# A change to a kernel

A Trainium2 kernel in raw Bass. Each change is traced through the code before it is run; then its result is given, and at the end why.

## The inputs

The reference program's inputs, by name, type and shape:

~~~text
L0_attn_x: float32 [4, 512, 512]
L0_attn_wq: float32 [2048, 512]
L0_attn_wk: float32 [512, 512]
L0_attn_wv: float32 [512, 512]
L0_attn_wo: float32 [512, 2048]
L0_attn_q_norm_w: float32 [2048]
L0_attn_k_norm_w: float32 [512]
L0_ffn_gate_w: float32 [1408, 512]
L0_ffn_up_w: float32 [1408, 512]
L0_ffn_down_w: float32 [512, 1408]
L0_ffn_gate_s: float32 [1408]
L0_ffn_up_s: float32 [1408]
L0_ffn_down_s: float32 [512]
~~~

## The kernel

This version passes the check below. Parts that the changes do not touch are left out, as marked.

~~~python
from contextlib import ExitStack
import concourse.bass as bass
import numpy as np
from concourse import mybir
F32 = mybir.dt.float32
F32R = mybir.dt.float32r
F16 = mybir.dt.float16
ACT = mybir.ActivationFunctionType
ALU = mybir.AluOpType
P = 128
B, T, D = 4, 512, 512
H, G, HD = 32, 8, 64
REP = H // G
WINDOW = 256
INTER = 1408
KC = D // P
TT = T // P
QC, KVC = H * HD // P, G * HD // P
WQKV = (H + 2 * G) * HD
NB = WINDOW // P + 1
WIN = NB * P
IC = INTER // P
RMS_EPS, LN_EPS = 1e-6, 1e-5
BIG = 1e30
VSCALE = 1024.0
NGEMM = QC + KVC + TT
NSQ = QC + KVC - 2
QK_RING = 4
LATE = 14
WBLOCKS = WQKV // T
UNITS = 2 * TT * REP
LAG = TT + 1
STEP = 6
START = 2
RING = 4
PIECE = 3
DMA = 16
RATIO = 2.0 ** (-8.0 / H)
TINY = 1e-30
CONSTANTS = 6
def projection_schedule():
    order, norms, late = [], iter(range(LATE)), iter(range(LATE, QC + KVC))
    for n in range(NGEMM):
        order.append(("gemm", n))
        order += [("late norm", f) for _, f in zip(range(2), late)]
        if n == QC + 1:
            order.append(("root", 0))
        if n > QC:
            order += [("norm", f) for _, f in zip(range(2), norms)]
        if n == QC + KVC + 1:
            order.append(("root", 1))
    return order
def feed_forward_pieces():
    return [(kind, c, min(PIECE, IC - c)) for c in range(0, IC, PIECE) for kind in ("gate", "up", "down")]
SCHEDULE = projection_schedule()
PIECES = feed_forward_pieces()
def attention_loops(eng, attend):
    attend(0)
    with eng.Fori(1, LAG) as n:
        attend(n)
    attend(LAG, 0)
    with eng.Fori(1, TT) as i:
        attend(LAG + i, i)
    with eng.Fori(0, TT) as i:
        attend(LAG + TT + i, TT + i)
    with eng.Fori(0, TT - 1) as i:
        attend(LAG + 2 * TT + i, 2 * TT + i)
def at_least(eng, sem, value):
    if isinstance(value, int) and value <= 0:
        return
    eng.wait_ge(sem, value)
def part_products(a_hi, a_lo, b_hi, b_lo):
    return ((a_hi, b_hi), (a_lo, b_hi), (a_hi, b_lo))
def window(i):
    first = max(0, i - NB + 1)
    return first, i - first + 1, (first - i + NB - 1) * P
def qk_stores(b, f):
    return DMA * ((QC + KVC) // QK_RING * b + f // QK_RING)
def sandwich_layer(nc, x, wqT, wkT, wvT, woT, q_norm, k_norm, gateT, upT, downT, gate_s, up_s, down_s, out):
# ... lines 80 to 82 left out
    q_scr = nc.dram_tensor("q_scr", [B * H, HD, 2, T], F32, kind="Internal").ap()
    k_scr = nc.dram_tensor("k_scr", [B * G, HD, 2, T], F32, kind="Internal").ap()
    v_scr = nc.dram_tensor("v_scr", [B * G, P, TT, 2 * HD], F16, kind="Internal").ap()
    o_scr = nc.dram_tensor("o_scr", [B * TT, TT, P, 2 * REP * HD], F32, kind="Internal").ap()
    vn_scr = nc.dram_tensor("vn_scr", [P, G * HD], F32, kind="Internal").ap()
    z_scr = nc.dram_tensor("z_scr", [B * TT, P, D], F32, kind="Internal").ap()
    with ExitStack() as ctx:
        def sb(scope, name, shape, dt=F32):
            return scope.enter_context(nc.sbuf_tensor(name, shape, dt))
        def sem(name):
            return ctx.enter_context(nc.semaphore(name))
        def sems(names):
            return [sem(name) for name in names.split()]
        bank = [ctx.enter_context(nc.psum_tensor(f"bank{i}", [P, 512], F32)) for i in range(8)]
        ident = sb(ctx, "ident", [P, P])
# ... lines 98 to 105 left out
        warm = sb(ctx, "warm", [P, 1])
        dist = sb(ctx, "dist", [P, WIN])
        slopes = sb(ctx, "slopes", [P, H + 4 * REP])
        early = ctx.enter_context(ExitStack())
        bias = sb(early, "bias", [P, 2, REP, WIN])
        with ExitStack() as s1:
            w_hi = sb(s1, "w_hi", [P, KC, WQKV], F32R)
            w_lo = sb(s1, "w_lo", [P, KC, WQKV], F32R)
            xT_hi = sb(s1, "xT_hi", [P, KC, T], F32R)
            xT_lo = sb(s1, "xT_lo", [P, KC, T], F32R)
            x_in = sb(s1, "x_in", [P, TT, D])
            raw = sb(s1, "raw", [P, QC + KVC, T])
            square = sb(s1, "square", [P, 2, T])
            sum_sq = sb(s1, "sum_sq", [P, 2, T])
            inv_rms = sb(s1, "inv_rms", [P, 2, T])
            v_out = sb(s1, "v_out", [P, 2, G, 2, HD], F16)
            qn_raw = sb(s1, "qn_raw", [P, QC])
            norm_w = sb(s1, "norm_w", [P, QC + KVC])
            with ExitStack() as before_norms:
                w_stage = sb(before_norms, "w_stage", [P, 2, KC, T])
            qk = sb(s1, "qk", [P, QK_RING, 2, T], F32R)
        with ExitStack() as s2:
            wo_hi = sb(s2, "wo_hi", [P, QC, D], F32R)
            wo_lo = sb(s2, "wo_lo", [P, QC, D], F32R)
            wo_stage = sb(s2, "wo_stage", [P, TT, D])
            q_st = sb(s2, "q_st", [P, 2, REP, T], F32R)
            k_st = sb(s2, "k_st", [P, 2, 2, T], F32R)
            v_st = sb(s2, "v_st", [P, 2, TT, 2 * HD], F16)
            v_norm = sb(s2, "v_norm", [P, G + 2, HD])
            u_sb = sb(s2, "u_sb", [P, RING, WIN])
            low = sb(s2, "low", [P, RING])
            p_sb = sb(s2, "p_sb", [P, RING, WIN])
            pT_hi = sb(s2, "pT_hi", [P, RING, WIN], F16)
            pT_lo = sb(s2, "pT_lo", [P, RING, WIN], F16)
            p_sum = sb(s2, "p_sum", [P, TT, REP])
            inv_sum = sb(s2, "inv_sum", [P, 2, REP])
            o_low = sb(s2, "o_low", [P, REP, HD])
            o_raw = sb(s2, "o_raw", [P, 2, REP, HD])
            o_mid = sb(s2, "o_mid", [P, REP, HD])
            o_out = sb(s2, "o_out", [P, 2, REP, HD])
            o_in = sb(s2, "o_in", [P, TT, 2 * REP * HD])
            oT_hi = sb(s2, "oT_hi", [P, 2, 4, P], F32R)
            oT_lo = sb(s2, "oT_lo", [P, 2, 4, P], F32R)
            x_res = sb(s2, "x_res", [P, D])
            y_n = sb(s2, "y_n", [P, D])
            z_out = sb(s2, "z_out", [P, D])
        early.close()
        with ExitStack() as s4:
# ... lines 154 to 175 left out
        ln_stats, ln_moments, ln_var, ln_rstd, ln_done = sems("ln_stats ln_moments ln_var ln_rstd ln_done")
        xT_psum, xT_hi_ready, xT_ready, gemm_done = sems("xT_psum xT_hi_ready xT_ready gemm_done")
        raw_ready, sq_ready, acc_ready, ssq_psum, root_ready, inv_ready = sems(
            "raw_ready sq_ready acc_ready ssq_psum root_ready inv_ready")
        scaled, qk_hi_ready, qk_ready, v_hi_ready, v_ready = sems("scaled qk_hi_ready qk_ready v_hi_ready v_ready")
# ... lines 181 to 208 left out
        def hold(eng):
            eng.sem_inc(held, 1)
        @block.sync
        def _(sp):
            w_src = [wqT[:, T * j:T * j + T] for j in range(H * HD // T)] + [wkT, wvT]
            def load_weights(j):
                at_least(sp, w_ready, j - 1)
                sp.dma_start(w_stage[:, j % 2], w_src[j].rearrange("(k p) n -> p k n", p=P)).then_inc(w_loaded[j % 2], DMA)
            sp.dma_start(x_in[:], x_t[0]).then_inc(x_loaded, DMA)
            load_weights(0)
            sp.dma_start(qn_raw[:], q_norm).then_inc(norm_loaded, DMA)
# ... lines 220 to 222 left out
            def project(b, last=False):
                if not last:
                    sp.wait_ge(xT_psum, KC * b + KC)
                    sp.dma_start(x_in[:], x_t[bass.ds(b + 1, 1)].rearrange("a p i d -> p (a i) d")).then_inc(x_loaded, DMA)
                for kind, n in SCHEDULE:
                    if kind == "gemm" and n == QC + 1 and isinstance(b, int) and b == 0:
                        sp.wait_ge(v_norm_ready, 1)
                        sp.dma_start(vn_scr, raw[:, QC + KVC - 1]).then_inc(vn_stored, DMA)
                    if kind == "gemm" and n >= QC + KVC:
                        i = n - QC - KVC
                        sp.wait_ge(v_ready, TT * b + i + 1)
                        sp.dma_start(v_scr[bass.ds(b * G, G), :, i].rearrange("g p n -> p g n"),
                                     v_out[:, i % 2].rearrange("p g t d -> p g (t d)")).then_inc(v_stored[i % 2], DMA)
                    if kind == "root" and n == 0 and last:
                        stage1_stored(b)
                        sp.wait_ge(vn_stored, DMA)
                    if kind == "norm":
                        store_qk(b, n)
                    if kind == "late norm" and not (isinstance(b, int) and b == 0):
                        store_qk(b - 1, n)
            def store_qk(b, f):
                sp.wait_ge(qk_ready, (QC + KVC) * b + f + 1)
                scr, head = (q_scr, b * H + 2 * f) if f < QC else (k_scr, b * G + 2 * (f - QC))
                sp.dma_start(scr[bass.ds(head, 2)].rearrange("h d t n -> (h d) t n"),
                             qk[:, f % QK_RING].bitcast(F32)).then_inc(qk_stored[f % QK_RING], DMA)
            def stage1_stored(batches):
                for s in range(QK_RING):
                    sp.wait_ge(qk_stored[s], qk_stores(batches, 0))
                for s in range(2):
                    sp.wait_ge(v_stored[s], DMA * batches * TT // 2)
            project(0)
            with sp.Fori(1, B - 1) as b:
                project(b)
            project(B - 1, last=True)
            def load_heads(n, s):
                at_least(sp, pv_done, UNITS * (n - 1) + UNITS // 2 * (s + 1))
                g = 2 * n + s
                for copy in range(2):
                    sp.dma_start(k_st[copy:P:2, s].bitcast(F32),
                                 k_scr[bass.ds(g, 1)].rearrange("a d t n -> (a d) t n")).then_inc(heads_loaded[s], DMA)
                sp.dma_start(q_st[:, s].bitcast(F32),
                             q_scr[bass.ds(g * REP, REP)].rearrange("h d t n -> (d t) h n")).then_inc(heads_loaded[s], DMA)
                sp.dma_start(v_st[:, s],
                             v_scr[bass.ds(g, 1)].rearrange("a p i n -> (a p) i n")).then_inc(heads_loaded[s], DMA)
            def store_o(n, s, tiles):
                for i in tiles:
                    sp.wait_ge(o_ready, 2 * TT * n + TT * s + i + 1)
                    sp.dma_start(o_scr[bass.ds(n, 1), i, :, s * REP * HD:(s + 1) * REP * HD].rearrange("a p c -> (a p) c"),
                                 o_out[:, i % 2].rearrange("p r d -> p (r d)")).then_inc(o_stored[i % 2], DMA)
            def load_o(b, i):
                at_least(sp, oT_psum, 4 * (TT * b + i))
                sp.dma_start(o_in[:], o_scr[bass.ds(b * TT, TT), bass.ds(i, 1)].rearrange("g a p c -> p (g a) c")).then_inc(tile_loaded, DMA)
            def load_residual(t):
                at_least(sp, z_ready, t)
                sp.dma_start(x_res[:], x_flat[bass.ds(t, 1)].rearrange("a p d -> (a p) d")).then_inc(res1_loaded, DMA)
            def store_z(t):
                sp.wait_ge(z_ready, t + 1)
                sp.dma_start(z_scr[bass.ds(t, 1)].rearrange("a p d -> (a p) d"), z_out[:]).then_inc(z_stored, DMA)
            def load_wo(group):
                at_least(sp, wo_ready, TT * group)
                sp.dma_start(wo_stage[:], woT.rearrange("(g c p) d -> g p c d", g=QC // TT, p=P)[bass.ds(group, 1)]
                             .rearrange("a p c d -> p (a c) d")).then_inc(wo_loaded, DMA)
            def attend(n, tile=None, wo=False):
                load_heads(n, 0)
                if tile is not None:
                    for k in range(2):
                        sp.wait_ge(o_stored[k], DMA * (4 * (n - 1) + 2 - k))
                    hold(sp)
                    load_o(*tile)
                store_o(n - 1, 0, [TT - 1])
                store_o(n - 1, 1, range(TT - 1))
                load_heads(n, 1)
                store_o(n - 1, 1, [TT - 1])
                store_o(n, 0, [0])
                if tile is not None:
                    t = TT * tile[0] + tile[1]
                    if not isinstance(t, int):
                        store_z(t - 1)
                    load_residual(t)
                store_o(n, 0, range(1, TT - 1))
                if wo:
                    load_wo(n)
            sp.wait_ge(gemm_done, NGEMM * B)
            load_heads(0, 0)
            load_heads(0, 1)
            sp.dma_start(v_norm[:, 0:G].rearrange("p g d -> p (g d)"), vn_scr).then_inc(vn_loaded, DMA)
            sp.dma_start(v_norm[:, G:G + 2].rearrange("p g d -> p (g d)"), vn_scr[:, 0:2 * HD]).then_inc(vn_loaded, DMA)
            for f in range(LATE, QC + KVC):
                store_qk(B - 1, f)
            load_wo(0)
            stage1_stored(B)
            store_o(0, 0, range(TT - 1))
            with sp.Fori(1, LAG - 1) as n:
                attend(n, wo=True)
            attend(LAG - 1)
            attend(LAG, (0, 0))
            with sp.Fori(1, TT) as i:
                attend(LAG + i, (0, i))
            with sp.Fori(0, TT) as i:
# ... lines 322 to 337 left out
            def load_z(tile, m, done):
                sp.dma_start(tile[:], z_scr[bass.ds(TT * m, TT)].rearrange("i p d -> p i d")).then_inc(done, DMA)
# ... lines 340 to 366 left out
        def _(pool):
            nc.gpsimd.memset(ident[:], 0.0).then_inc(const_ready, 1)
            nc.gpsimd.memset(ones[:], 1.0).then_inc(const_ready, 1)
            nc.gpsimd.memset(minus_half[:], -0.5).then_inc(const_ready, 1)
# ... lines 371 to 375 left out
            def inverse_root(count, var_ready, value, done):
                pool.wait_ge(var_ready, value)
                nc.gpsimd.tensor_tensor(out=rstd[:, 0:count], in0=var_eps[:, 0:count], in1=minus_half[:, 0:count],
                                        op=ALU.pow).then_inc(done, 1)
            inverse_root(TT, ln_var, 1, ln_rstd)
            nc.gpsimd.iota(dist[:], pattern=[[-1, WIN]], base=WINDOW, channel_multiplier=1,
                           allow_small_or_imprecise_dtypes=True).then_inc(dist_ready, 1)
            for h in range(H + 4 * REP):
                nc.gpsimd.memset(slopes[:, h:h + 1], float(np.float32(RATIO ** (h % H)))).then_inc(dist_ready, 1)
# ... lines 385 to 413 left out
            def split_wo(group, i):
                chunk = bass.ds(TT * group + i, 1)
                pool.wait_ge(wo_loaded, DMA * (group + 1))
                hold(pool)
                nc.gpsimd.tensor_copy(wo_hi[:, chunk], wo_stage[:, i:i + 1]).then_inc(wo_hi_ready, 1)
                pool.wait_ge(wo_hi_ready, TT * group + i + 1)
                hold(pool)
                nc.gpsimd.tensor_tensor(out=wo_lo[:, chunk], in0=wo_stage[:, i:i + 1], in1=wo_hi[:, chunk].bitcast(F32),
                                        op=ALU.subtract).then_inc(wo_ready, 1)
            def add_residual(t):
                pool.wait_ge(y_normed, t + 1)
                pool.wait_ge(res1_loaded, DMA * (t + 1))
                at_least(pool, z_stored, DMA * t)
                nc.gpsimd.tensor_tensor(out=z_out[:], in0=y_n[:], in1=x_res[:], op=ALU.add).then_inc(z_ready, 1)
            def attend(n, q, tile=None, wo=False):
                for i in range(TT // 2, TT):
                    finish_o(n - 1, q - 1, 1, i)
                make_bias(n, q, 1)
                for i in range(TT):
                    finish_o(n, q, 0, i)
                    if wo:
                        split_wo(n - 1, i)
                    if i == 0 and tile is not None and not (isinstance(tile, int) and tile == 0):
                        add_residual(tile - 1)
                make_bias(n + 1, q + 1, 0)
                for i in range(TT // 2):
                    finish_o(n, q, 1, i)
                if tile is not None:
                    inverse_root(1, y_var, tile + 1, y_rstd)
# ... lines 443 to 474 left out
            with pool.Fori(0, B - 1) as m:
                feed_forward(m)
            feed_forward(B - 1, last=True)
        @block.scalar
        def _(act):
            act.wait_ge(const_ready, CONSTANTS)
            nc.scalar.activation(warm[:], ones[:, 0:1], ACT.Sqrt)
            def round_xT(b):
                for kc in range(KC):
                    act.wait_ge(xT_psum, KC * b + kc + 1)
                    nc.scalar.activation(xT_hi[:, kc], bank[4 + kc % 2][:], ACT.Copy).then_inc(xT_hi_ready, 1)
            def square_v():
                act.wait_ge(w_loaded[1], DMA * WBLOCKS // 2)
                for kc in range(KC):
                    nc.scalar.activation(raw[:, QC + kc], w_stage[:, 1, kc], ACT.Square).then_inc(v_squared, 1)
            def norm_of_v():
                act.wait_ge(v_norm_psum, 1)
                nc.scalar.activation(raw[:, QC + KVC - 1], bank[7][:], ACT.Sqrt, scale=VSCALE ** -2,
                                     bias=eps_tiny[:]).then_inc(v_norm_ready, 1)
            def norm(b, f):
                act.wait_ge(scaled, (QC + KVC) * b + f + 1)
                at_least(act, qk_stored[f % QK_RING], qk_stores(b, f))
                nc.scalar.activation(qk[:, f % QK_RING, 0], raw[:, f], ACT.Copy).then_inc(qk_hi_ready, 1)
            def project(b, last=False):
                first = isinstance(b, int) and b == 0
                for kind, n in SCHEDULE:
                    if kind == "norm":
                        norm(b, n)
                    elif kind == "late norm":
                        if not first:
                            norm(b - 1, n)
                    elif kind == "root":
                        act.wait_ge(ssq_psum, 2 * b + n + 1)
                        if first and n == 1:
                            act.wait_ge(v_scaled, 1)
                        nc.scalar.activation(inv_rms[:, n], bank[6 + n][:], ACT.Sqrt, scale=1.0 / (D if n else H * HD),
                                             bias=eps_rms[:]).then_inc(root_ready, 1)
                    elif kind == "gemm" and n < QC + KVC:
                        if first and n == QC - 1:
                            square_v()
                        if first and n == QC:
                            norm_of_v()
                        if first and n == QC + KVC - 1:
                            act.wait_ge(vn_stored, DMA)
                            act.wait_ge(v_inv_ready, 1)
                        act.wait_ge(gemm_done, NGEMM * b + n + 1)
                        at_least(act, qk_ready, (QC + KVC) * (b - 1) + n + 1)
                        nc.scalar.activation(raw[:, n], bank[n % 4][:], ACT.Copy).then_inc(raw_ready, 1)
                        if n in (0, QC):
                            at_least(act, ssq_psum, 2 * (b - 1) + n // QC + 1)
                            dst = sum_sq[:, n // QC]
                        else:
                            m = n - 1 - n // QC
                            at_least(act, acc_ready, NSQ * b + m - 1)
                            dst = square[:, m % 2]
                        nc.scalar.activation(dst, bank[n % 4][:], ACT.Square).then_inc(sq_ready, 1)
                    elif kind == "gemm":
                        i = n - QC - KVC
                        act.wait_ge(gemm_done, NGEMM * b + n + 1)
                        at_least(act, v_stored[i % 2], DMA * (TT // 2 * b + i // 2))
                        nc.scalar.activation(v_out[:, i % 2, :, 0], bank[n % 4][:].rearrange("p (g d) -> p g d", g=G),
                                             ACT.Copy).then_inc(v_hi_ready, 1)
                if not last:
                    round_xT(b + 1)
            round_xT(0)
            project(0)
            with act.Fori(1, B - 1) as b:
                project(b)
            project(B - 1, last=True)
            for f in range(LATE, QC + KVC):
                norm(B - 1, f)
            nc.scalar.activation(warm[:], ones[:, 0:1], ACT.Exp)
            def exps(n, u):
                A, i, r = UNITS * n + u, u // REP % TT, u % REP
                a, w = 2 * TT * n + u // REP, P * window(i)[1]
                act.wait_ge(u_ready, A + 1)
                at_least(act, pT_psum, A - RING + 1)
                if r == 0:
                    at_least(act, inv_sum_ready, a - TT + 1)
                nc.scalar.activation(p_sb[:, u % RING, 0:w], u_sb[:, u % RING, 0:w], ACT.Exp, scale=-1.0,
                                     bias=low[:, u % RING:u % RING + 1],
                                     accum_out=p_sum[:, i, r:r + 1]).then_inc(p_ready, 1)
            def round_pT(n, u):
                A, w = UNITS * n + u, P * window(u // REP % TT)[1]
                act.wait_ge(pT_psum, A + 1)
                at_least(act, pv_done, A - RING + 1)
                nc.scalar.activation(pT_hi[:, u % RING, 0:w], bank[2 + u % 2][:, 0:w], ACT.Copy).then_inc(pT_hi_ready, 1)
            def copy_low(n, u):
                act.wait_ge(pv_done, UNITS * n + u + 1)
                at_least(act, o_raw_ready, 2 * TT * n + u // REP)
                nc.scalar.activation(o_low[:], bank[4 + u // REP % 2][:].rearrange("p (r t d) -> p r t d", r=REP, t=2)[:, :, 1],
                                     ACT.Copy).then_inc(o_low_ready, 1)
            def round_oT(t, m):
                act.wait_ge(oT_psum, 4 * t + m + 1)
                at_least(act, oT_used, 4 * t + m - 1)
                nc.scalar.activation(oT_hi[:, m % 2].rearrange("p c n -> p (c n)"), bank[6][:], ACT.Copy).then_inc(oT_hi_ready, 1)
            def attend(n, tile=None):
                for u in range(UNITS):
                    for lag, work in ((2, round_pT), (0, exps), (5, copy_low)):
                        nn, uu = (n, u - lag) if u >= lag else (n - 1, UNITS + u - lag)
                        if not (isinstance(nn, int) and nn < 0) and (work is not copy_low or uu % REP == REP - 1):
                            work(nn, uu)
                    m, at = divmod(u - START - 1, STEP)
                    if tile is not None and m in range(4) and at == 0:
                        round_oT(tile, m)
            attention_loops(act, attend)
            round_pT(B * TT - 1, UNITS - 2)
            copy_low(B * TT - 1, UNITS - 1 - REP)
            round_pT(B * TT - 1, UNITS - 1)
# ... lines 584 to 588 left out
            def round_zT(m):
                for kc in range(KC):
                    act.wait_ge(zT_psum, KC * m + kc + 1)
                    nc.scalar.activation(zT_hi[:, kc], bank[kc][:], ACT.Copy).then_inc(zT_hi_ready, 1)
            def feed_forward(m, last=False):
                for c in range(IC):
                    C = IC * m + c
                    if isinstance(m, int) and m == 0 and c % PIECE == 0:
                        for j in range(c, c + 3):
                            kind, at, size = PIECES[j]
                            act.wait_ge(f_loaded[j % 2], DMA * (j // 2 + 1))
                            src, hi, _ = piece(j)
                            nc.scalar.activation(hi, src, ACT.Copy).then_inc(f_hi_ready, 1)
                    if isinstance(m, int) and m == 0 and c == 0:
                        act.wait_ge(scales_loaded, 3 * DMA)
# ... lines 604 to 607 left out
                    at_least(act, down_done, C - 1 + (c == 0))
                    nc.scalar.activation(h_hi[:, c % 2], hid[:], ACT.Copy).then_inc(h_hi_ready, 1)
                if not last:
                    round_zT(m + 1)
# ... lines 612 to 617 left out
        def _(dve):
            def layer_stats(k, loaded, value, tiles, stats_ready, moments_ready, var_ready):
                count = len(tiles)
                dve.wait_ge(loaded, value)
                for i, tile in enumerate(tiles):
                    nc.vector.bn_stats(stats[:, i], tile).then_inc(stats_ready, 1)
                for i in range(count):
                    dve.wait_ge(stats_ready, count * k + i + 1)
                    hold(dve)
                    nc.vector.bn_aggr(moments[:, i], stats[:, i]).then_inc(moments_ready, 1)
                dve.wait_ge(moments_ready, count * k + count)
                nc.vector.tensor_scalar_add(var_eps[:, 0:count], moments[:, 0:count, 1], LN_EPS).then_inc(var_ready, 1)
            def layer_norm(k, dst, src, i, rstd_ready, normed):
                dve.wait_ge(rstd_ready, k + 1)
                nc.vector.tensor_scalar(dst, src, moments[:, i, 0:1], rstd[:, i:i + 1], ALU.subtract, ALU.mult).then_inc(normed, 1)
            def stats_x(b):
                layer_stats(b, x_loaded, DMA * (b + 1), [x_in[:, i] for i in range(TT)], ln_stats, ln_moments, ln_var)
            def norm_x(b):
                for i in range(TT):
                    layer_norm(b, x_in[:, i], x_in[:, i], i, ln_rstd, ln_done)
            def split_xT(b):
                for kc in range(KC):
                    dve.wait_ge(xT_hi_ready, KC * b + kc + 1)
                    nc.vector.tensor_tensor(xT_lo[:, kc], bank[4 + kc % 2][:], xT_hi[:, kc].bitcast(F32), ALU.subtract).then_inc(xT_ready, 1)
            def split_weights(j):
                hi, lo = (w[:, :, T * j:T * j + T] for w in (w_hi, w_lo))
                dve.wait_ge(w_loaded[j % 2], DMA * (j // 2 + 1))
                if j == WBLOCKS - 1:
                    dve.wait_ge(v_norm_ready, 1)
                    nc.vector.reciprocal(inv_rms[:, 1], raw[:, QC + KVC - 1]).then_inc(v_inv_ready, 1)
                    dve.wait_ge(v_inv_ready, 1)
                    nc.vector.tensor_tensor(w_stage[:, 1], w_stage[:, 1], inv_rms[:, 1:2].broadcast_to([P, KC, T]), ALU.mult).then_inc(v_scaled, 1)
                    dve.wait_ge(v_scaled, 1)
                nc.vector.tensor_copy(hi, w_stage[:, j % 2]).then_inc(w_hi_ready, 1)
                dve.wait_ge(w_hi_ready, j + 1)
                nc.vector.tensor_tensor(lo, w_stage[:, j % 2], hi.bitcast(F32), ALU.subtract).then_inc(w_ready, 1)
            def split_raw(b, f):
                dve.wait_ge(qk_hi_ready, (QC + KVC) * b + f + 1)
                nc.vector.tensor_tensor(qk[:, f % QK_RING, 1], raw[:, f], qk[:, f % QK_RING, 0].bitcast(F32), ALU.subtract).then_inc(qk_ready, 1)
            def norm(b, f):
                dve.wait_ge(inv_ready, 2 * b + f // QC + 1)
                nc.vector.scalar_tensor_tensor(raw[:, f], raw[:, f], norm_w[:, f:f + 1], inv_rms[:, f // QC],
                                               ALU.mult, ALU.mult).then_inc(scaled, 1)
                if f:
                    split_raw(b, f - 1)
                if f == QC + KVC - 1:
                    split_raw(b, f)
            def project(b, last=False):
                first = isinstance(b, int) and b == 0
                for kind, n in SCHEDULE:
                    if kind == "norm":
                        norm(b, n)
                    elif kind == "late norm":
                        if not first:
                            norm(b - 1, n)
                    elif kind == "root":
                        dve.wait_ge(root_ready, 2 * b + n + 1)
                        nc.vector.reciprocal(inv_rms[:, n], inv_rms[:, n]).then_inc(inv_ready, 1)
                    elif n < QC + KVC:
                        if first and n == 0:
                            split_weights(0)
                        if first and n % 4 == 1:
                            split_weights(n // 4 + 1)
                        if not last and n == QC:
                            stats_x(b + 1)
                        if n not in (0, QC):
                            m = n - 1 - n // QC
                            dve.wait_ge(sq_ready, (QC + KVC) * b + n + 1)
                            at_least(dve, acc_ready, NSQ * b + m)
                            nc.vector.tensor_tensor(sum_sq[:, n // QC], sum_sq[:, n // QC], square[:, m % 2], ALU.add).then_inc(acc_ready, 1)
                        if not last and n == QC + KVC - 1:
                            norm_x(b + 1)
                    else:
                        dve.wait_ge(v_hi_ready, TT * b + n - QC - KVC + 1)
                        nc.vector.tensor_tensor(v_out[:, (n - QC) % 2, :, 1], bank[n % 4][:].rearrange("p (g d) -> p g d", g=G), v_out[:, (n - QC) % 2, :, 0],
                                                ALU.subtract).then_inc(v_ready, 1)
                if not last:
                    split_xT(b + 1)
            stats_x(0)
            norm_x(0)
            dve.wait_ge(norm_loaded, 2 * DMA)
            nc.vector.tensor_scalar_mul(norm_w[:, 0:QC], qn_raw[:], -HD ** -0.5).then_inc(norm_ready, 1)
            split_xT(0)
            dve.wait_ge(norm_ready, 1)
            project(0)
            with dve.Fori(1, B - 1) as b:
                project(b)
            project(B - 1, last=True)
            for f in range(LATE, QC + KVC):
                norm(B - 1, f)
            def add_bias(n, u):
                A, i = UNITS * n + u, u // REP % TT
                _, tiles, at = window(i)
                w = P * tiles
                if u % (UNITS // 2) == 0:
                    dve.wait_ge(bias_ready, 2 * n + 2 * u // UNITS + 1)
                dve.wait_ge(s_psum, A + 1)
                at_least(dve, p_ready, A - RING + 1)
                hold(dve)
                nc.vector.tensor_tensor_reduce(out=u_sb[:, u % RING, 0:w], in0=bank[u % 2][:, 0:w],
                                               in1=bias[:, 2 * u // UNITS, u % REP, at:at + w], scale=1.0, scalar=BIG,
                                               op0=ALU.add, op1=ALU.min, accum_out=low[:, u % RING:u % RING + 1]).then_inc(u_ready, 1)
            def split_pT(n, u):
                w = P * window(u // REP % TT)[1]
                dve.wait_ge(pT_hi_ready, UNITS * n + u + 1)
                nc.vector.tensor_tensor(pT_lo[:, u % RING, 0:w], bank[2 + u % 2][:, 0:w], pT_hi[:, u % RING, 0:w],
                                        ALU.subtract).then_inc(pT_ready, 1)
            def invert_sums(n, u):
                a = 2 * TT * n + u // REP
                dve.wait_ge(p_ready, UNITS * n + u + 1)
                at_least(dve, o_mid_ready, a - 1)
                nc.vector.reciprocal(inv_sum[:, u // REP % 2], p_sum[:, u // REP % TT]).then_inc(inv_sum_ready, 1)
            def add_low(n, u):
                a = 2 * TT * n + u // REP
# ... lines 732 to 736 left out
            def split_oT(t, m):
                dve.wait_ge(oT_hi_ready, 4 * t + m + 1)
                nc.vector.tensor_tensor(oT_lo[:, m % 2].rearrange("p c n -> p (c n)"), bank[6][:],
                                        oT_hi[:, m % 2].rearrange("p c n -> p (c n)").bitcast(F32), ALU.subtract).then_inc(oT_ready, 1)
            def stats_y(t, acc):
                layer_stats(t, oT_used, 4 * t + 4, [acc[:]], y_stats, y_moments, y_var)
            def norm_y(t, acc):
                at_least(dve, z_ready, t)
                layer_norm(t, y_n[:], acc[:], 0, y_rstd, y_normed)
            def attend(n, tile=None):
                for u in range(UNITS):
                    add_bias(n, u)
                    for lag, work in ((2, split_pT), (1, invert_sums), (6, add_low)):
                        nn, uu = (n, u - lag) if u >= lag else (n - 1, UNITS + u - lag)
                        if not (isinstance(nn, int) and nn < 0) and (work is split_pT or uu % REP == REP - 1):
                            work(nn, uu)
                    m, at = divmod(u - START - 2, STEP)
                    if tile is not None and m in range(4) and at == 0:
                        split_oT(tile, m)
                    if u == START and tile is not None and not (isinstance(tile, int) and tile == 0):
                        norm_y(tile - 1, bank[7])
                if tile is not None:
                    stats_y(tile, bank[7])
            attention_loops(dve, attend)
# ... lines 761 to 765 left out
            def finish_tile(t, acc, acc_before):
                for m in range(4):
                    split_oT(t, m)
                    if m == 0:
                        norm_y(t - 1, acc_before)
                stats_y(t, acc)
# ... lines 772 to 776 left out
            def stats_z(m):
                layer_stats(m, z_loaded, DMA * (m + 1), [z_in[:, i] for i in range(TT)], z_stats, z_moments, z_var)
            def norm_z(m):
                for i in range(TT):
                    layer_norm(m, z_in[:, i], z_in[:, i], i, z_rstd, z_normed)
            def split_zT(m):
                for kc in range(KC):
                    dve.wait_ge(zT_hi_ready, KC * m + kc + 1)
                    nc.vector.tensor_tensor(zT_lo[:, kc], bank[kc][:], zT_hi[:, kc].bitcast(F32), ALU.subtract).then_inc(zT_ready, 1)
            def feed_forward(m, last=False):
                first = isinstance(m, int) and m == 0
                for c in range(IC):
                    C = IC * m + c
                    if first and c % PIECE == 0:
                        for j in range(c, c + 3):
                            src, hi, lo = piece(j)
                            dve.wait_ge(f_hi_ready, j + 1)
                            nc.vector.tensor_tensor(lo, src, hi.bitcast(F32), ALU.subtract).then_inc(f_ready, 1)
                    if not last and c == IC - 2:
                        stats_z(m + 1)
# ... lines 797 to 803 left out
                    dve.wait_ge(h_hi_ready, C + 1)
                    nc.vector.tensor_tensor(h_lo[:, c % 2], hid[:], h_hi[:, c % 2].bitcast(F32), ALU.subtract).then_inc(h_ready, 1)
                if not last:
                    split_zT(m + 1)
                dve.wait_ge(down_done, IC * (m + 1))
                at_least(dve, out_stored, DMA * m)
                for i in range(TT):
                    nc.vector.tensor_tensor(y_s[:, i], bank[4 + i][:], down_sc[:], ALU.mult).then_inc(ys_ready, 1)
                layer_stats(m, ys_ready, TT * (m + 1), [y_s[:, i] for i in range(TT)], f_stats, f_moments, f_var)
                for i in range(TT):
# ... lines 814 to 819 left out
            with dve.Fori(1, B - 1) as m:
                feed_forward(m)
            feed_forward(B - 1, last=True)
        @block.tensor
        def _(pe):
            pe.wait_ge(const_ready, CONSTANTS)
            def transpose_x(b):
                for kc in range(KC):
                    pe.wait_ge(ln_done, TT * b + TT)
                    at_least(pe, xT_ready, KC * b + kc - 1)
                    for i in range(TT):
                        last = nc.tensor.transpose(bank[4 + kc % 2][:, P * i:P * i + P], x_in[:, i, P * kc:P * kc + P], ident[:])
                    last.then_inc(xT_psum, 1)
            def sum_squares(b, n):
                pe.wait_ge(acc_ready, NSQ * b + (NSQ if n else QC - 1))
                pe.wait_ge(sq_ready, (QC + KVC) * b + (QC + KVC if n else QC))
                at_least(pe, root_ready, 2 * (b - 1) + n + 1)
                if n and isinstance(b, int) and b == 0:
                    pe.wait_ge(v_norm_ready, 1)
                nc.tensor.matmul(bank[6 + n][:], ones[:], sum_sq[:, n], start=True, stop=True).then_inc(ssq_psum, 1)
            def project(b, last=False):
                first = isinstance(b, int) and b == 0
                for n in range(NGEMM):
                    if first and n == QC:
                        for kc in range(KC):
                            pe.wait_ge(v_squared, kc + 1)
                            mm = nc.tensor.matmul(bank[7][:], ones[:], raw[:, QC + kc], start=(kc == 0), stop=(kc == KC - 1))
                        mm.then_inc(v_norm_psum, 1)
                    if first and n % 4 == 0:
                        pe.wait_ge(w_ready, n // 4 + 1)
                    if n < 4:
                        at_least(pe, v_ready, TT * (b - 1) + n + 1)
                    else:
                        pe.wait_ge(sq_ready, (QC + KVC) * b + n - 4 + 1)
                    for kc in range(KC):
                        if n == 0:
                            pe.wait_ge(xT_ready, KC * b + kc + 1)
                        if n < QC + KVC:
                            cols = slice(P * n, P * n + P)
                            parts = part_products(w_hi[:, kc, cols], w_lo[:, kc, cols], xT_hi[:, kc], xT_lo[:, kc])
                        else:
                            i = n - QC - KVC
                            tokens, cols = slice(P * i, P * i + P), slice(WQKV - G * HD, WQKV)
                            parts = part_products(xT_hi[:, kc, tokens], xT_lo[:, kc, tokens], w_hi[:, kc, cols], w_lo[:, kc, cols])
                        for k, (lhs, rhs) in enumerate(parts):
                            mm = nc.tensor.matmul(bank[n % 4][:], lhs, rhs, start=(kc == 0 and k == 0), stop=(kc == KC - 1 and k == 2))
                    mm.then_inc(gemm_done, 1)
                    if n == QC:
                        sum_squares(b, 0)
                    if n == QC + KVC:
                        sum_squares(b, 1)
                if not last:
                    transpose_x(b + 1)
            transpose_x(0)
            project(0)
            with pe.Fori(1, B - 1) as b:
                project(b)
            project(B - 1, last=True)
            def scores(n, u):
                A, s, i, r = UNITS * n + u, 2 * u // UNITS, u // REP % TT, u % REP
# ... lines 880 to 888 left out
            def transpose_p(n, u):
                A, tiles = UNITS * n + u, window(u // REP % TT)[1]
                pe.wait_ge(p_ready, A + 1)
                at_least(pe, pT_ready, A - 1)
                for j in range(tiles):
                    mm = nc.tensor.transpose(bank[2 + u % 2][:, P * j:P * j + P], p_sb[:, u % RING, P * j:P * j + P], ident[:])
                mm.then_inc(pT_psum, 1)
# ... lines 896 to 915 left out
            def project_o(t, m, products, acc):
                for j in products:
                    if j == 0:
                        pe.wait_ge(oT_ready, 4 * t + m + 1)
                    c, k = divmod(j, 3)
                    chunk = 4 * m + c
                    lhs, rhs = part_products(oT_hi[:, m % 2, c], oT_lo[:, m % 2, c], wo_hi[:, chunk], wo_lo[:, chunk])[k]
                    mm = nc.tensor.matmul(acc[:], lhs, rhs, start=(chunk == 0 and k == 0), stop=(chunk == QC - 1 and k == 2))
                    if j == 11:
                        mm.then_inc(oT_used, 1)
            def attend(n, tile=None):
                for u in range(UNITS):
                    scores(n, u)
                    for lag, work in ((2, transpose_p), (4, weigh_values)):
                        nn, uu = (n, u - lag) if u >= lag else (n - 1, UNITS + u - lag)
                        if not (isinstance(nn, int) and nn < 0):
                            work(nn, uu)
                    if tile is not None:
                        m, at = divmod(u - START, STEP)
                        if m in range(4) and at == 0:
                            transpose_o(tile, m)
                        m, at = divmod(u - START - 4, STEP)
                        if m in range(4):
                            if m == 0 and at == 0:
                                at_least(pe, y_normed, tile)
                                if isinstance(tile, int):
                                    pe.wait_ge(wo_ready, QC)
                            project_o(tile, m, (2 * at, 2 * at + 1), bank[7])
            attention_loops(pe, attend)
            for u in range(UNITS - 2, UNITS):
                transpose_p(B * TT - 1, u)
            for u in range(UNITS - 4, UNITS):
                weigh_values(B * TT - 1, u)
            def finish_tile(t, acc):
                transpose_o(t, 0)
# ... lines 951 to 967 left out
            def gate_and_up(m, c):
                C = IC * m + c
# ... lines 970 to 1003 left out
def kernel(L0_attn_x, L0_attn_wq, L0_attn_wk, L0_attn_wv, L0_attn_wo, L0_attn_q_norm_w, L0_attn_k_norm_w,
# ... lines 1005 to 1007 left out
    def columns(a):
        return a.reshape(-1, P).T
# ... lines 1010 to 1017 left out
    args = {name: nc.dram_tensor(name, a.shape, mybir.dt.from_np(a.dtype), kind="ExternalInput").ap() for name, a in arrays.items()}
    out = nc.dram_tensor("out", (B, T, D), F32, kind="ExternalOutput").ap()
# ... lines 1020 to 1023 left out
~~~

## The check

Each version is built for the chip and then run in the instruction-level simulator with its race detector on. The run must end, and the outputs must be finite and agree with the reference within bounds. A version can fail by a data race, a semaphore race, a deadlock, NaN or inf, wrong values, a read of memory that it has not written, or a refusal by the build. The simulator fills memory that was never written with NaN and refuses most reads of bytes that still belong to an earlier tile.

## Change 1, to the kernel above

~~~diff
--- before.py
+++ after.py
@@ -26,7 +26,7 @@
 NGEMM = QC + KVC + TT
 NSQ = QC + KVC - 2
 QK_RING = 4
-LATE = 14
+LATE = 7
 WBLOCKS = WQKV // T
 UNITS = 2 * TT * REP
 LAG = TT + 1
@@ -46,7 +46,7 @@
         if n == QC + 1:
             order.append(("root", 0))
         if n > QC:
-            order += [("norm", f) for _, f in zip(range(2), norms)]
+            order += [("norm", f) for _, f in zip(range(1), norms)]
         if n == QC + KVC + 1:
             order.append(("root", 1))
     return order
@@ -109,8 +109,8 @@
         early = ctx.enter_context(ExitStack())
         bias = sb(early, "bias", [P, 2, REP, WIN])
         with ExitStack() as s1:
-            w_hi = sb(s1, "w_hi", [P, KC, WQKV], F32R)
-            w_lo = sb(s1, "w_lo", [P, KC, WQKV], F32R)
+            w_hi = sb(s1, "w_hi", [P, WBLOCKS, KC, T], F32R)
+            w_lo = sb(s1, "w_lo", [P, WBLOCKS, KC, T], F32R)
             xT_hi = sb(s1, "xT_hi", [P, KC, T], F32R)
             xT_lo = sb(s1, "xT_lo", [P, KC, T], F32R)
             x_in = sb(s1, "x_in", [P, TT, D])
@@ -125,12 +125,11 @@
                 w_stage = sb(before_norms, "w_stage", [P, 2, KC, T])
             qk = sb(s1, "qk", [P, QK_RING, 2, T], F32R)
         with ExitStack() as s2:
-            wo_hi = sb(s2, "wo_hi", [P, QC, D], F32R)
-            wo_lo = sb(s2, "wo_lo", [P, QC, D], F32R)
-            wo_stage = sb(s2, "wo_stage", [P, TT, D])
             q_st = sb(s2, "q_st", [P, 2, REP, T], F32R)
             k_st = sb(s2, "k_st", [P, 2, 2, T], F32R)
             v_st = sb(s2, "v_st", [P, 2, TT, 2 * HD], F16)
+            wo_hi = sb(s2, "wo_hi", [P, QC, D], F32R)
+            wo_lo = sb(s2, "wo_lo", [P, QC, D], F32R)
             v_norm = sb(s2, "v_norm", [P, G + 2, HD])
             u_sb = sb(s2, "u_sb", [P, RING, WIN])
             low = sb(s2, "low", [P, RING])
@@ -143,6 +142,7 @@
             o_raw = sb(s2, "o_raw", [P, 2, REP, HD])
             o_mid = sb(s2, "o_mid", [P, REP, HD])
             o_out = sb(s2, "o_out", [P, 2, REP, HD])
+            wo_stage = sb(s2, "wo_stage", [P, TT, D])
             o_in = sb(s2, "o_in", [P, TT, 2 * REP * HD])
             oT_hi = sb(s2, "oT_hi", [P, 2, 4, P], F32R)
             oT_lo = sb(s2, "oT_lo", [P, 2, 4, P], F32R)
@@ -236,6 +236,9 @@
                     if kind == "root" and n == 0 and last:
                         stage1_stored(b)
                         sp.wait_ge(vn_stored, DMA)
+                        sp.wait_ge(gemm_done, NGEMM * b + QC)
+                        load_heads(0, 0)
+                        load_heads(0, 1)
                     if kind == "norm":
                         store_qk(b, n)
                     if kind == "late norm" and not (isinstance(b, int) and b == 0):
@@ -250,10 +253,6 @@
                     sp.wait_ge(qk_stored[s], qk_stores(batches, 0))
                 for s in range(2):
                     sp.wait_ge(v_stored[s], DMA * batches * TT // 2)
-            project(0)
-            with sp.Fori(1, B - 1) as b:
-                project(b)
-            project(B - 1, last=True)
             def load_heads(n, s):
                 at_least(sp, pv_done, UNITS * (n - 1) + UNITS // 2 * (s + 1))
                 g = 2 * n + s
@@ -264,6 +263,10 @@
                              q_scr[bass.ds(g * REP, REP)].rearrange("h d t n -> (d t) h n")).then_inc(heads_loaded[s], DMA)
                 sp.dma_start(v_st[:, s],
                              v_scr[bass.ds(g, 1)].rearrange("a p i n -> (a p) i n")).then_inc(heads_loaded[s], DMA)
+            project(0)
+            with sp.Fori(1, B - 1) as b:
+                project(b)
+            project(B - 1, last=True)
             def store_o(n, s, tiles):
                 for i in tiles:
                     sp.wait_ge(o_ready, 2 * TT * n + TT * s + i + 1)
@@ -303,14 +306,12 @@
                 if wo:
                     load_wo(n)
             sp.wait_ge(gemm_done, NGEMM * B)
-            load_heads(0, 0)
-            load_heads(0, 1)
             sp.dma_start(v_norm[:, 0:G].rearrange("p g d -> p (g d)"), vn_scr).then_inc(vn_loaded, DMA)
             sp.dma_start(v_norm[:, G:G + 2].rearrange("p g d -> p (g d)"), vn_scr[:, 0:2 * HD]).then_inc(vn_loaded, DMA)
             for f in range(LATE, QC + KVC):
                 store_qk(B - 1, f)
+            stage1_stored(B)
             load_wo(0)
-            stage1_stored(B)
             store_o(0, 0, range(TT - 1))
             with sp.Fori(1, LAG - 1) as n:
                 attend(n, wo=True)
@@ -480,9 +481,10 @@
             act.wait_ge(const_ready, CONSTANTS)
             nc.scalar.activation(warm[:], ones[:, 0:1], ACT.Sqrt)
             def round_xT(b):
+                at_least(act, gemm_done, NGEMM * b)
                 for kc in range(KC):
                     act.wait_ge(xT_psum, KC * b + kc + 1)
-                    nc.scalar.activation(xT_hi[:, kc], bank[4 + kc % 2][:], ACT.Copy).then_inc(xT_hi_ready, 1)
+                    nc.scalar.activation(xT_hi[:, kc], bank[4 + kc][:], ACT.Copy).then_inc(xT_hi_ready, 1)
             def square_v():
                 act.wait_ge(w_loaded[1], DMA * WBLOCKS // 2)
                 for kc in range(KC):
@@ -530,19 +532,17 @@
                         nc.scalar.activation(dst, bank[n % 4][:], ACT.Square).then_inc(sq_ready, 1)
                     elif kind == "gemm":
                         i = n - QC - KVC
+                        if n == NGEMM - 1 and not last:
+                            round_xT(b + 1)
                         act.wait_ge(gemm_done, NGEMM * b + n + 1)
                         at_least(act, v_stored[i % 2], DMA * (TT // 2 * b + i // 2))
                         nc.scalar.activation(v_out[:, i % 2, :, 0], bank[n % 4][:].rearrange("p (g d) -> p g d", g=G),
                                              ACT.Copy).then_inc(v_hi_ready, 1)
-                if not last:
-                    round_xT(b + 1)
             round_xT(0)
             project(0)
             with act.Fori(1, B - 1) as b:
                 project(b)
             project(B - 1, last=True)
-            for f in range(LATE, QC + KVC):
-                norm(B - 1, f)
             nc.scalar.activation(warm[:], ones[:, 0:1], ACT.Exp)
             def exps(n, u):
                 A, i, r = UNITS * n + u, u // REP % TT, u % REP
@@ -574,6 +574,8 @@
                         nn, uu = (n, u - lag) if u >= lag else (n - 1, UNITS + u - lag)
                         if not (isinstance(nn, int) and nn < 0) and (work is not copy_low or uu % REP == REP - 1):
                             work(nn, uu)
+                    if isinstance(n, int) and n == 0 and u + LATE < QC + KVC:
+                        norm(B - 1, u + LATE)
                     m, at = divmod(u - START - 1, STEP)
                     if tile is not None and m in range(4) and at == 0:
                         round_oT(tile, m)
@@ -638,9 +640,9 @@
             def split_xT(b):
                 for kc in range(KC):
                     dve.wait_ge(xT_hi_ready, KC * b + kc + 1)
-                    nc.vector.tensor_tensor(xT_lo[:, kc], bank[4 + kc % 2][:], xT_hi[:, kc].bitcast(F32), ALU.subtract).then_inc(xT_ready, 1)
+                    nc.vector.tensor_tensor(xT_lo[:, kc], bank[4 + kc][:], xT_hi[:, kc].bitcast(F32), ALU.subtract).then_inc(xT_ready, 1)
             def split_weights(j):
-                hi, lo = (w[:, :, T * j:T * j + T] for w in (w_hi, w_lo))
+                hi, lo = w_hi[:, j], w_lo[:, j]
                 dve.wait_ge(w_loaded[j % 2], DMA * (j // 2 + 1))
                 if j == WBLOCKS - 1:
                     dve.wait_ge(v_norm_ready, 1)
@@ -688,11 +690,11 @@
                         if not last and n == QC + KVC - 1:
                             norm_x(b + 1)
                     else:
+                        if n == NGEMM - 1 and not last:
+                            split_xT(b + 1)
                         dve.wait_ge(v_hi_ready, TT * b + n - QC - KVC + 1)
                         nc.vector.tensor_tensor(v_out[:, (n - QC) % 2, :, 1], bank[n % 4][:].rearrange("p (g d) -> p g d", g=G), v_out[:, (n - QC) % 2, :, 0],
                                                 ALU.subtract).then_inc(v_ready, 1)
-                if not last:
-                    split_xT(b + 1)
             stats_x(0)
             norm_x(0)
             dve.wait_ge(norm_loaded, 2 * DMA)
@@ -703,8 +705,6 @@
             with dve.Fori(1, B - 1) as b:
                 project(b)
             project(B - 1, last=True)
-            for f in range(LATE, QC + KVC):
-                norm(B - 1, f)
             def add_bias(n, u):
                 A, i = UNITS * n + u, u // REP % TT
                 _, tiles, at = window(i)
@@ -750,6 +750,8 @@
                         nn, uu = (n, u - lag) if u >= lag else (n - 1, UNITS + u - lag)
                         if not (isinstance(nn, int) and nn < 0) and (work is split_pT or uu % REP == REP - 1):
                             work(nn, uu)
+                    if isinstance(n, int) and n == 0 and u + LATE < QC + KVC:
+                        norm(B - 1, u + LATE)
                     m, at = divmod(u - START - 2, STEP)
                     if tile is not None and m in range(4) and at == 0:
                         split_oT(tile, m)
@@ -824,11 +826,11 @@
         def _(pe):
             pe.wait_ge(const_ready, CONSTANTS)
             def transpose_x(b):
+                pe.wait_ge(ln_done, TT * b + TT)
+                at_least(pe, root_ready, 2 * b)
                 for kc in range(KC):
-                    pe.wait_ge(ln_done, TT * b + TT)
-                    at_least(pe, xT_ready, KC * b + kc - 1)
                     for i in range(TT):
-                        last = nc.tensor.transpose(bank[4 + kc % 2][:, P * i:P * i + P], x_in[:, i, P * kc:P * kc + P], ident[:])
+                        last = nc.tensor.transpose(bank[4 + kc][:, P * i:P * i + P], x_in[:, i, P * kc:P * kc + P], ident[:])
                     last.then_inc(xT_psum, 1)
             def sum_squares(b, n):
                 pe.wait_ge(acc_ready, NSQ * b + (NSQ if n else QC - 1))
@@ -851,16 +853,18 @@
                         at_least(pe, v_ready, TT * (b - 1) + n + 1)
                     else:
                         pe.wait_ge(sq_ready, (QC + KVC) * b + n - 4 + 1)
+                    if n == NGEMM - 1 and not last:
+                        transpose_x(b + 1)
                     for kc in range(KC):
                         if n == 0:
                             pe.wait_ge(xT_ready, KC * b + kc + 1)
                         if n < QC + KVC:
-                            cols = slice(P * n, P * n + P)
-                            parts = part_products(w_hi[:, kc, cols], w_lo[:, kc, cols], xT_hi[:, kc], xT_lo[:, kc])
+                            j, cols = n // TT, slice(P * (n % TT), P * (n % TT) + P)
+                            parts = part_products(w_hi[:, j, kc, cols], w_lo[:, j, kc, cols], xT_hi[:, kc], xT_lo[:, kc])
                         else:
                             i = n - QC - KVC
-                            tokens, cols = slice(P * i, P * i + P), slice(WQKV - G * HD, WQKV)
-                            parts = part_products(xT_hi[:, kc, tokens], xT_lo[:, kc, tokens], w_hi[:, kc, cols], w_lo[:, kc, cols])
+                            tokens = slice(P * i, P * i + P)
+                            parts = part_products(xT_hi[:, kc, tokens], xT_lo[:, kc, tokens], w_hi[:, WBLOCKS - 1, kc], w_lo[:, WBLOCKS - 1, kc])
                         for k, (lhs, rhs) in enumerate(parts):
                             mm = nc.tensor.matmul(bank[n % 4][:], lhs, rhs, start=(kc == 0 and k == 0), stop=(kc == KC - 1 and k == 2))
                     mm.then_inc(gemm_done, 1)
@@ -868,8 +872,6 @@
                         sum_squares(b, 0)
                     if n == QC + KVC:
                         sum_squares(b, 1)
-                if not last:
-                    transpose_x(b + 1)
             transpose_x(0)
             project(0)
             with pe.Fori(1, B - 1) as b:
~~~

### Trace

1. Hunks in order.
- `LATE` goes from 14 to 7; one in-batch norm per gemm instead of two. This touches `SCHEDULE` on SP, ACT and DVE.
- `w_hi`/`w_lo` become `[P, WBLOCKS, KC, T]`, the same bytes.
- In s2, `q_st`, `k_st`, `v_st` come first and `wo_stage` moves later; addresses shift against s1.
- SP: the head loads move into `project(last)` behind `gemm_done >= NGEMM*b+QC`; `stage1_stored(B)` now precedes `load_wo(0)`.
- ACT: `round_xT` gains a `gemm_done` wait, reads `bank[4+kc]`, and runs before the V copy of gemm 23; the tail norms move into `attend(0)`.
- DVE: the same for `split_xT`, but without a `gemm_done` wait, and for the norms; `split_weights` indexes by block.
- PE: `transpose_x` writes banks 4 to 7, waits on `root_ready`, drops the `xT_ready` wait, and runs before gemm 23; weight slices change.

2. Constants: QC=16, KVC=4, TT=4, NGEMM=24, WBLOCKS=6, NSQ=18. Norms 0..6 follow gemms 17..23, seven in all, matching LATE. Late norms 7..19 follow gemms 0..6, two each and one at the end. Root 0 follows gemm 17, root 1 follows gemm 21.

3. Do late norms read `inv_rms[:,0]` before root 0 of the next batch overwrites it? ACT runs `norm(b-1, 19)` after gemm 6, waiting on `scaled`, which covers every DVE scale; the root comes at gemm 17. Closed by `act.wait_ge(scaled, ...)`.

4. Can the raw-slot wait deadlock? ACT gemm n waits `qk_ready >= 20(b-1)+n+1`. At the end of batch b-1 DVE has split 0..5, giving 6. After gemm 0, norms 7, 8 split 6 and 7, giving 8; after gemm 5 the count is 18; after gemm 6, norm 19 splits 18 and 19, giving 20. Gemm 6 needs 7 and gemm 19 needs 20. Each split needs `qk_hi_ready` from an ACT norm that lies earlier on ACT. No cycle.

5. Weight slices: gemm n<20 uses block n//4, columns 128(n%4), equal to the old flat column 128n. V uses block 5, the old columns 2560..3071. The `w_ready` waits are unchanged and agree.

6. Does `round_xT(b+1)` overwrite `xT_hi` while gemm 23 of batch b reads it? The call passes b+1, so the wait is `gemm_done >= 24(b+1)`, which includes gemm 23. PE issues the transposes, then gemm 23, and neither waits on `xT_hi_ready`. DVE's `xT_lo` write follows `xT_hi_ready`. Ordered, with no cycle: gemm 0 of b+1 needs `v_ready >= 4b+1` and `xT_ready`, both reachable.

7. Banks 4..7 in `transpose_x(b+1)`. Banks 6 and 7 were last read by roots 0 and 1 of b: `root_ready >= 2(b+1)` covers them. ACT's root 1 follows gemm 21 on ACT and needs `sum_squares(b,1)` after PE gemm 20, so it is reachable. Banks 4 and 5 were read by `split_xT(b)`, and PE waited `xT_ready >= 4b+4` in gemm 0 of b. The next `sum_squares(b+1,0)` into bank 6 comes after the same kind of wait. In batch 0 the V-norm matmul into bank 7 also follows the gemm 0 wait `xT_ready >= 4`. `ln_done >= 4(b+1)+4` comes from `norm_x(b+1)` at DVE gemm 19. All closed.

8. s1 addresses per partition, relative to the scope start, assuming scopes stack from the same base, in KiB: `w_hi` 0..48 (8 per block), `w_lo` 48..96, `xT_hi` 96..104, `xT_lo` 104..112, `x_in` 112..120, `raw` 120..160, `square`, `sum_sq`, `inv_rms` 160..172, `v_out` 172..176, norms 144 bytes, `qk` about 176.1..192.1.

9. s2 addresses. The printed `q_st` is `[P, 2, REP, T]` fp32: 2·4·512·4 = 16 KiB, at 0..16. `k_st` is 8 KiB, 16..24. `v_st` is 2·4·128·2 = 2 KiB, 24..26. These cover `w_hi` blocks 0..2 and a quarter of block 3 (24..32), all Q blocks, last read by gemm 15. The wait `gemm_done >= 24b+16` covers gemm 15. The scratch data of batch 0 is covered by `stage1_stored(3)`: `qk_stores(3,0)` = 240, and SP has issued 60 stores, 15 per slot, after late norm 19. The count matches.

10. The rest of s2 in KiB: `wo_hi` 26..58, `wo_lo` 58..90, `v_norm` 90..92.5, `u_sb` 92.5..98.5, `low` 16 bytes, `p_sb` to about 104.5, `pT_hi` to 107.5, `pT_lo` to 110.5, `p_sum` and `inv_sum` 96 bytes, `o_low` to 111.6, `o_raw` to 113.6, `o_mid` to 114.6, `o_out` to 116.6, `wo_stage` 116.6..124.6, `o_in` to 132.6, the `oT` pair to 140.6, `x_res`, `y_n`, `z_out` to 146.6. Everything used in `attend(0)` lies below `raw`, so the deferred norms on `raw`, `inv_rms` and `qk` are untouched. `wo_stage` overlaps `raw[:,0..2]`, and `load_wo(0)` now sits behind `stage1_stored(4)`, which follows every split. Later tiles are loaded later on SP.

11. Removed ordering: the old `sp.wait_ge(gemm_done, 96)` stood before the head loads, so the first scores came after all projection gemms. Attention writers now: `u_sb` (over `w_lo` block 5 and `xT_hi`) is written after `s_psum`, from a matmul that PE runs after gemm 23. The Trainium skill, page PSUM, states that matmuls start and complete in program order, so `s_psum` implies gemm 23 has finished. `p_sb` and `pT` chain from `u_ready`. `v_norm` loads remain behind `gemm_done >= 96`.

12. PSUM at the first scores. `add_bias` reads `bank[u % 2]`, so scores u=0,1 write banks 0 and 1, which gemms 20 and 21 of batch 3 left for the ACT copy and the DVE subtract. Before, the loads sat on SP after the V-store waits `v_ready >= 16`, which ordered the scores behind those reads through `heads_loaded`. Now the loads are issued at root 0, before any V gemm, so `heads_loaded` carries no `v_ready`. PE's printed waits at gemms 20..23 are `sq_ready` up to 80, and `sum_squares(3,1)` waits `acc_ready`, `sq_ready` and `root_ready`; none covers `v_hi_ready` or `v_ready` 13 and 14. With `last`, no `transpose_x` runs either. In the printed lines nothing orders the scores write into bank 0 after ACT's and DVE's reads of gemm 20. The body of `scores` is left out and unchanged, so any wait it holds cannot be quoted. Banks 2 and 3 are safe: `transpose_p` waits `p_ready`, downstream of a DVE `add_bias` that the queue places after the V splits.

13. Deferred norms and cycles. ACT `norm(3,7+u)` needs `scaled` from DVE at the same u and `qk_stored` from SP's tail stores, which need only `qk_ready`. DVE's split at u needs ACT's norm at u-1. SP issues the `v_norm` loads before the tail stores, and `store_o` after them. ACT's `copy_low` depends on PE and DVE, and through DVE on Pool, not on SP's later stores before norm 19 is issued at u=12. No printed cycle.

14. Weighing. Layout, schedule counts and the x transposes close. The one order lost is step 12: moving `load_heads` ahead of the V stores removes the only printed chain from `v_ready` to the first score matmuls in banks 0 and 1, and the diff adds no PE wait. The Trainium skill, page PSUM, makes an unsynchronised write against another engine's read of a bank a collision. The forecast is a data race on bank 0 or 1 at the start of attention, unless the omitted `scores` already waits there.

Verdict before the run: it fails with a data race (chance of passing: 35 in 100).

### Result

The version failed with a data race.

~~~text
PsumBankConflict: PSUM bank conflict (core 0): PE WRITE(bank0) and the earlier Activation READ(bank0) both use PSUM bank 0, partitions 0-31, and nothing orders them: the earlier instruction is Activation instruction #265 and engine PE is only synchronized with Activation instructions through #263.
Prior Instruction I-3020 : ACT Activation wait:S[v_stored0]>=96 out=[dt.float16@v_out_set:[[2048, 128], [128, 8], [1, 64]]] in=[dt.float32@bank0_set:[[512, 128], [1, 512]], 0, 1, 0] func=ActivationFunctionType.Copy  update:S[v_hi_ready]++1
Current Instruction I-9853 :  PE Matmult wait:S[heads_loaded0]>=64 out=[dt.float32@bank0_set:[[512, 128], [1, 128]]] in=[dt.float32r@k_st_set:[[2048, 128], [1, 128]], dt.float32r@q_st_set:[[4096, 128], [1, 128]]] start_tensor_calc=True stop_tensor_calc=False tile_size=(128, 128) tile_position=(0, 0) 
~~~

## Trying a fix

Step 12 found it: PE's first score matmul writes bank 0 after only `heads_loaded0` >= 64, while Activation #265 (`v_hi_ready`) may still read it; PE is synchronized through #263. PE needs its own `v_ready` wait; 16 also frees banks 1 to 3 and keeps the loads early.

~~~diff
--- before.py
+++ after.py
@@ -878,4 +878,5 @@
                 project(b)
             project(B - 1, last=True)
+            pe.wait_ge(v_ready, TT * B)
             def scores(n, u):
                 A, s, i, r = UNITS * n + u, 2 * u // UNITS, u // REP % TT, u % REP
~~~

`v_ready` reaches 16 only after DVE's last V subtract, which waits for `v_hi_ready`, so both readers of banks 0 to 3 precede the first score. ACT and DVE reach those V copies without needing any score, and SP's V stores need none either, so no cycle arises. The deferred norms in `attend(0)` and the shifted s2 addresses have not run past this point; left-out lines could still hide a fault there. Chance of passing: 84 in 100.

The patched version passed the check.

The run confirms that the awaited `v_ready` count of 16 removes the conflict on bank 0 and that no further fault stops the check; the patched version was not run on a chip. It cures the fault. It waits for more than the first score needs, since bank 0 needs only 13. A finer place, which was not run, is the printed `attend` on PE, waiting for a `v_ready` of `TT * (B - 1) + u + 1` before `scores(n, u)` while `n` is 0 and `u` below 4.

## Why change 1 failed

The deciding rule is from the Trainium skill, page PSUM: two engines must be kept apart by semaphore per bank and quadrant. A collision raises an error and readers mostly get wrong data, so a chip is exposed whenever ACT or DVE has not finished reading bank 0 when the first score starts (not run).

Before the change, SP issued the loads behind `sp.wait_ge(v_ready, TT * b + i + 1)` up to 16, so `heads_loaded` carried that order.

The trace in hindsight. The forecast was right, and step 12 decided it.

One phrase in step 12 is false: "`heads_loaded` carries no `v_ready`". SP has already waited `v_ready` up to 12 for batch 2's V stores; only 13 to 16 are missing. In step 14, "the diff adds no PE wait" is false as written: it adds `at_least(pe, root_ready, 2 * b)`, though nothing between the V gemms and the first scores.

The result settles the doubt about the left-out `scores`: no wait there covers ACT's copy of gemm 20. Bank 1 and the queue-order argument for banks 2 and 3 were not tested on the failing version; the repair's wait covers them. Steps 8 to 10 assumed a shared scope base, and step 13 rested on the left-out `add_low` and `finish_o`; the patched version does not contradict them. Step 13's "DVE's split at u needs ACT's norm at u-1" fails at u=12: `norm(B - 1, 19)` also calls `split_raw(b, f)`, which needs ACT's norm at the same u. DVE issues the `scaled` increment before that wait, so no cycle follows. Its "SP's tail stores" is false for u=0 to 3: those norms wait for the stores of f=3 to 6, which SP issues inside `project(B - 1, last=True)`.

To carry over. When a load is moved earlier on a DMA-issuing queue, list the waits it used to stand behind, since its completion semaphore passed them on to the consumer. Then check that everything the consumer overwrites, PSUM banks included, is still ordered after the last reads of the previous phase.
